# A change to a kernel

A Trainium2 kernel in raw Bass. Each change is traced through the code before it is run; then its result is given, and at the end why.

## The inputs

From the reference program:

~~~python
kernel_name = 'mk_gnn_ffn_d1_gnn_r16_0338d9'
~~~

The reference program's inputs, by name, type and shape:

~~~text
x: float32 [625, 768]
src: int32 [20000]
dst: int32 [20000]
L0_gnn_W1: float32 [768, 1024]
L0_gnn_a_src1: float32 [4, 256]
L0_gnn_a_dst1: float32 [4, 256]
L0_gnn_b1: float32 [1024]
L0_gnn_g1: float32 [1024]
L0_gnn_be1: float32 [1024]
L0_gnn_Wr1: float32 [768, 1024]
L0_gnn_br1: float32 [1024]
L0_gnn_W2: float32 [1024, 768]
L0_gnn_a_src2: float32 [1, 768]
L0_gnn_a_dst2: float32 [1, 768]
L0_gnn_b2: float32 [768]
L0_gnn_g2: float32 [768]
L0_gnn_be2: float32 [768]
L0_gnn_Wr2: float32 [1024, 768]
L0_gnn_br2: float32 [768]
L0_ffn_ln1_g: float32 [768]
L0_ffn_ln1_b: float32 [768]
L0_ffn_ln2_g: float32 [768]
L0_ffn_ln2_b: float32 [768]
L0_ffn_Wq: float32 [12, 768, 64]
L0_ffn_Wk: float32 [12, 768, 64]
L0_ffn_Wv: float32 [12, 768, 64]
L0_ffn_Wp: float32 [768, 768]
L0_ffn_bp: float32 [768]
L0_ffn_Wg: float32 [768, 8]
L0_ffn_W1: float32 [8, 768, 3072]
L0_ffn_b1: float32 [8, 3072]
L0_ffn_W2: float32 [8, 3072, 768]
L0_ffn_b2: float32 [8, 768]
~~~

## The kernel

This version passes the check below. Parts that the changes do not touch are left out, as marked.

~~~python
from contextlib import ExitStack
import concourse.bass as bass
from concourse import mybir
F32, F16, I32, U32 = mybir.dt.float32, mybir.dt.float16, mybir.dt.int32, mybir.dt.uint32
ACT = mybir.ActivationFunctionType
ALU = mybir.AluOpType
AX_X = mybir.AxisListType.X
BIG = 1e30
# ... lines 9 to 14 stand in the diff
    for t in range(T):
        plan += [(("xl1", t), "A"), (("count", t), "D")]
    for layer, heads in ((1, HEADS), (2, 1)):
        if layer == 2:
            for t in range(T + 1):
                if t < T:
                    plan.append((("h1T", t), "D"))
                if t >= 1:
                    plan.append((("xl2", t - 1), "A"))
        n = heads * T
        for i in range(n + 2):
            if i == 0:
                plan.append((("src_row", layer, 0), "A"))
            elif i % T == T - 2 and i // T + 1 < heads:
                plan.append((("src_row", layer, i // T + 1), "A"))
            if 1 <= i <= n:
# ... lines 31 to 42 stand in the diff
        if i < n:
            plan.append((("score", i), "D"))
        if 2 <= i < n + 2:
            plan.append((("attT", i - 2), "D"))
        if i >= 3:
            plan.append((("pv", i - 3), "D"))
    plan += [(("OT", t), "D") for t in range(T)]
    for t in range(T + 3):
        if t < T:
            plan.append((("proj", t), "D"))
        if 2 <= t < T + 2:
            plan.append((("h2T", t - 2), "A"))
        if t >= 3:
            plan.append((("gate", t - 3), "A"))
    plan += [(("rank",), "D"), (("ids",), "D")]
    return plan
def gnn_moe_kernel(nc, x, src, dst, g_W1, g_as1, g_ad1, g_b1, g_g1, g_be1, g_Wr1, g_br1, g_W2, g_as2, g_ad2,
                   g_b2, g_g2, g_be2, g_Wr2, g_br2, ln1_g, ln1_b, ln2_g, ln2_b, Wq, Wk, Wv, Wp, bp, Wg,
                   W1, b1, W2, b2, out):
    N, D = x.shape
    NE = src.shape[0]
    P = 125
    T = N // P
    HEADS, HID = g_as1.shape
    HC = HEADS * HID
    FH, _, HS = Wq.shape
    E, _, DF = W1.shape
    KD, KH = D // 128, HC // 128
    FC = FH * HS // 128
    G, J = 40, NE // (40 * P)
    assert T * P == N and G * J * P == NE and FC * 128 == FH * HS and HS == 64
    SCALE = float(D) ** -0.5
    EPS = 1e-5
# ... lines 76 to 78 left out
    assert CW == BANK and C % 2 == 0
    BR = 128
    NB = T + E - 1
    assert BR * T >= N
    plan = item_plan(T, HEADS, FH, FC)
# ... lines 84 to 89 left out
    NOWHERE = 2048
    assert N < NOWHERE
    with ExitStack() as ctx:
# ... lines 93 to 96 left out
        TW, XW, CWD = KH * (N + 1), T * D, T * N
        low = ctx.enter_context(nc.sbuf_tensor("low", [128, TW + 2 * XW + CWD], F32))
        psum = ctx.enter_context(nc.psum_tensor("psum", [128, SLOTS * SLOT], F32))
        def A(slot, at, n, parts=128):
            return area[0:parts, slot * SW + at:slot * SW + at + n]
        def v3(ap, a):
            return ap.rearrange("p (a b) -> p a b", a=a)
        T_ = low[:, 0:TW]
        X_ = low[0:P, TW:TW + XW]
        S_ = low[0:P, TW + XW:TW + 2 * XW]
        C_ = low[0:P, TW + 2 * XW:TW + 2 * XW + CWD]
        aT6 = v3(T_[:, 0:KD * N], KD)
        h1T = [v3(T_[:, q * KH * (N + 1) // 2:(q + 1) * KH * (N + 1) // 2].bitcast(F16), KH) for q in range(2)]
        tok = v3(X_, T)
        total = v3(S_, T)
# ... lines 112 to 115 left out
        def parts(slot, n):
            return [A(slot, q * n // 2, n // 2).bitcast(F16) for q in range(2)]
        SCALE_UP = 64.0
        staged = A(5, 0, KH * D)
        w2_parts, wr2_parts = parts(0, KH * D), parts(1, KH * D)
        row_a = [A(2, 0, HC, P), A(2, HC, HC, P)]
        AHEAD_G = 4
        oh_src = A(5, 0, AHEAD_G * J * NP // 2, P).bitcast(F16)
        oh_dst = A(5, AHEAD_G * J * NP // 2, AHEAD_G * J * 64, P).bitcast(F16)
        iota16 = A(2, 3556, 313, P).bitcast(F16)
        zero16 = A(2, 3869, BANK // 2).bitcast(F16)
# ... lines 127 to 129 left out
        agg2 = v3(A(2, 0, T * D, P), T)
        row1 = {n: A(3, i * HC, HC, P) for i, n in enumerate(("br1", "b1", "g1", "be1"))}
        row2 = {n: A(3, i * D, D, P) for i, n in enumerate(("br2", "b2", "g2", "be2"))}
        probT = [v3(A(3, 4096 + i * N, N, P), T) for i in range(2)]
        eT = A(3, 4096 + 2 * N, 2 * J * 2 * G, P).rearrange("p (a j g) -> p a j g", a=2, j=J)
        distance = A(2, 4125, NP // 2, P).bitcast(F16)
        xl1, xl2 = v3(A(4, 0, T * HC, P), T), v3(A(4, 0, T * D, P), T)
# ... lines 137 to 147 stand in the diff
        assert len(q_places) == 2 * FH and 19 * QW <= SW and 2 * KW + N + D + P + QW <= SW
        QT = [[v3(q_places[2 * h + part].bitcast(F16), T) for part in range(2)] for h in range(FH)]
        KT = [v3(A(3, part * KW, KW).bitcast(F16), FC) for part in range(2)]
        Vt = [v3(A(2, part * T * D // 2, T * D // 2, P).bitcast(F16), T) for part in range(2)]
        O = v3(A(0, 0, T * D, P), T)
        causal = A(3, 2 * KW, N, P)
        bp_row = A(3, 2 * KW + N, D, P)
        n1 = [low[0:P, TW + 2 * XW + q * D:TW + 2 * XW + (q + 1) * D] for q in range(4)]
        assert 4 * D <= CWD
        ROWS = 5
        abuf = [low[0:P, TW + 2 * XW + i * N:TW + 2 * XW + (i + 1) * N] for i in range(ROWS)]
        attT = [[v3(A(4, at + part * T * 64, T * 64, P).bitcast(F16), T) for part in range(2)]
# ... lines 160 to 164 left out
        assert 2 * KW + N + D + P + QW + 1 + CW <= SW and E * C == 48
        W1W, W2W = KD * CW // 2, CK * D // 2
        w1_s = [[v3(A(c, q * W1W, W1W).bitcast(F16), KD) for q in range(2)] for c in range(C)]
        w2_s = [[v3(A(c, 2 * W1W + q * W2W, W2W).bitcast(F16), CK) for q in range(2)] for c in range(C)]
        RING = 6
        raw = [low[:, at + q * W1W:at + (q + 1) * W1W] for at in (TW, TW + 2 * XW, TW + XW) for q in range(2)]
        assert W1W == W2W and 2 * W1W + D <= XW and 2 * W1W <= CWD
        y_o = low[:, TW + 2 * W1W:TW + 2 * W1W + D]
        xt = T_[:, 0:D]
        turned = v3(xt, KD)
        at_t = [D]
        def carve(n):
            at_t[0] += n
            assert at_t[0] <= 4400
            return T_[:, at_t[0] - n:at_t[0]]
        ht = [v3(carve(D // 2).bitcast(F16), KD) for _ in range(2)]
        hid = [carve(CW) for _ in range(2)]
        hidT = [[v3(carve(CW // 2).bitcast(F16), CK) for _ in range(2)] for _ in range(2)]
# ... lines 183 to 186 left out
        assert U % RING == 0
# ... lines 188 to 195 left out
        def small(parts, *shape, dt=F32):
# ... lines 197 to 199 left out
            v = smalls[0:parts, carved[0]:carved[0] + n]
            carved[0] += n
            assert carved[0] <= 528
            if dt is not F32:
                v = v.bitcast(dt)
            return v3(v, shape[0]) if len(shape) == 2 else v
        ident, ones = small(128, 128), small(128, 128)
# ... lines 207 to 212 stand in the diff
        wg_s = small(128, KD, E)
        token_id = small(P, T)
        tab = small(1, 4, NB, dt=I32)
        nblocks = small(1, 1, dt=I32)
        at3 = 4096 + 2 * N + 4 * J * G
# ... lines 218 to 220 left out
        assert at3 + 45 <= SW
        at2 = [5120]
        def scratch(parts, *shape):
            n = shape[0] * (shape[1] if len(shape) == 2 else 1)
            v = A(2, at2[0], n, parts)
            at2[0] += n
            assert at2[0] <= SW
# ... lines 228 to 233 left out
        before = A(3, 2 * KW + N + D, PP // 2, P).bitcast(F16)[:, 0:P]
        ones16 = scratch(P, PP // 2).bitcast(F16)[:, 0:P]
        sel16 = v3(scratch(P, T * E // 2).bitcast(F16), T)
        reached, here = scratch(P, T, NB + 1), scratch(P, T, NB)
        first_rows, row_in, block_of = scratch(P, NB + 1), scratch(P, T), scratch(P, T)
        iota128 = scratch(P, 64).bitcast(F16)
        here16 = v3(scratch(P, T * NB // 2).bitcast(F16), T)
        ids_f = scratch(128, NB)
        row_hot = v3(A(2, 0, T * 64, P).bitcast(F16), T)
        b2_parts = T_[0:112, 3760:3760 + D // 2].bitcast(F16)
        ids_all = T_[:, 3760 + D // 2:3760 + D // 2 + NB + 3].bitcast(U32)
        ids_now, ids_next = (T_[:, k:k + 1].bitcast(U32) for k in (3760 + D // 2 + NB + 3, 3760 + D // 2 + NB + 4))
        assert KD * (N + 1) <= 3760 and 3760 + D // 2 + NB + 5 <= 4400
        b1_parts = T_[0:112, 4400:4400 + CW // 2].bitcast(F16)
        b1_pick = T_[0:112, 4400 + CW // 2:4400 + CW // 2 + E * C // 2].bitcast(F16)
# ... lines 249 to 252 left out
        wq_in, wk_in, wv_in, wp_in, late_in = sem("wq_in"), sem("wk_in"), sem("wv_in"), sem("wp_in"), sem("late_in")
# ... lines 254 to 257 left out
        pstep = sem("pstep")
# ... lines 259 to 265 left out
        var_ok, rstd_ok = sem("var_ok"), sem("rstd_ok")
        ln_done = {n: sem(f"ln_{n}") for n in ("x0", "n1", "n2")}
        row_ok, pair_ok, neg_ok, exp_ok, prob_ok = (sem(n) for n in ("row_ok", "pair_ok", "neg_ok", "exp_ok", "prob_ok"))
        epi_a, epi_b, epi_c = sem("epi_a"), sem("epi_b"), sem("epi_c")
# ... lines 270 to 274 left out
        w_high, w_low = sem("w_high"), sem("w_low")
        h1_high, hT_high, hT_low, OT_high = sem("h1_high"), sem("hT_high"), sem("hT_low"), sem("OT_high")
# ... lines 277 to 297 left out
        def done(eng, name):
            eng.wait_ge(made, item[name] + 1)
        def was_emptied(eng, name):
            who, n = emptied[item[name]]
            eng.wait_ge(act_emptied if who == "A" else dve_emptied, n)
        def tview(name, k, n, parts=128):
# ... lines 304 to 310 left out
        PARTS = ((0, 0), (0, 1), (1, 0))
# ... lines 312 to 352 left out
        def _(sp):
            sp.dma_start(edge_i[:, 0, :], src.rearrange("(g n) -> g n", g=G)).then_inc(edges_in, 16)
            sp.dma_start(edge_i[:, 1, :], dst.rearrange("(g n) -> g n", g=G)).then_inc(edges_in, 16)
            for t in range(T):
                for r0, r1 in ((0, 112), (112, P)):
                    sp.dma_start(tok[r0:r1, t, :], x[t * P + r0:t * P + r1, :]).then_inc(x_in[t], 16)
# ... lines 359 to 369 left out
            sp.dma_start(v3(staged, KH), g_W2.rearrange("(k p) n -> p k n", p=128)).then_inc(w2g_in, 16)
            sp.wait_ge(g_low, 1)
            sp.dma_start(v3(staged, KH), g_Wr2.rearrange("(k p) n -> p k n", p=128)).then_inc(wr2g_in, 16)
            sp.wait_ge(epi_c, T)
            for n, a in (("br2", g_br2), ("b2", g_b2), ("g2", g_g2), ("be2", g_be2)):
                sp.dma_start(row2[n], bcast(a, P)).then_inc(rows2_in, 16)
# ... lines 376 to 384 left out
            for t in range(T):
                sp.dma_start(total[:, t, :], x[t * P:(t + 1) * P, :]).then_inc(x2_in, 16)
            sp.wait_ge(w_low, 1)
            load_heads(staged[:, 0:KD * D], Wq, wq_in)
            sp.wait_ge(epi_b, 2 * T)
# ... lines 390 to 395 left out
            for p0 in (0, 64):
                sp.dma_start(b2_rows[p0:p0 + E, :], b2).then_inc(late_in, 16)
# ... lines 398 to 400 left out
            for t in range(T):
                sp.wait_ge(ln_done["n2"], t + 1)
# ... lines 403 to 405 left out
                for r0, r1 in ((0, 112), (112, P)):
                    sp.dma_start(total_dram[t * P + r0:t * P + r1, :], total[r0:r1, t, :]).then_inc(total_out, 16)
# ... lines 408 to 428 left out
        def _(pool):
            n = [0]
            def link(ins):
                n[0] += 1
                ins.then_inc(pstep, 1)
                pool.wait_ge(pstep, n[0])
# ... lines 435 to 439 left out
            link(pool.memset(half, -0.5))
# ... lines 441 to 449 left out
            norms = [0]
            def inverse_root(t0, t1):
                norms[0] += 1
                pool.wait_ge(var_ok, norms[0])
                link(pool.tensor_scalar(rstd[:, t0:t1], mv[:, t0:t1, 1], EPS, None, ALU.add))
                pool.tensor_tensor(rstd[:, t0:t1], rstd[:, t0:t1], half[:, t0:t1], ALU.pow).then_inc(rstd_ok, 1)
            for t in range(T):
                inverse_root(t, t + 1)
            def split(loaded, n, whole, high_low):
                pool.wait_ge(loaded, n)
                link(pool.tensor_scalar(whole, whole, SCALE_UP, None, ALU.mult))
                link(pool.tensor_copy(high_low[0], whole))
                pool.tensor_tensor(high_low[1], whole, high_low[0], ALU.subtract).then_inc(weights_split, 1)
            inverse_root(0, T)
            pool.wait_ge(rows1_in, 64)
            for t in range(T):
                pool.wait_ge(epi_a, t + 1)
                link(pool.tensor_tensor(agg1[:, t, :], agg1[:, t, :], row1["g1"], ALU.mult))
# ... lines 468 to 482 stand in the diff
            pool.memset(q_places[-1], 0.0).then_inc(zeroed, 1)
            pool.wait_ge(w_low, 3)
            link(pool.memset(causal, 0.0))
            link(pool.affine_select(out=causal[:, N - P:N], in_=causal[:, N - P:N], compare_op=ALU.is_ge, fill=-BIG,
                                    base=0, pattern=[[-1, P]], channel_multiplier=1))
            pool.wait_ge(hT_low, T)
            link(pool.memset(ones16, 1.0))
            link(pool.memset(before, 1.0))
# ... lines 491 to 498 stand in the diff
                           allow_small_or_imprecise_dtypes=True))
            link(pool.iota(iota128, pattern=[[1, 128]], base=0, channel_multiplier=0,
                           allow_small_or_imprecise_dtypes=True))
            link(pool.iota(block_no, pattern=[[1, NB]], base=0, channel_multiplier=0, allow_small_or_imprecise_dtypes=True))
# ... lines 503 to 513 stand in the diff
            done(pool, ("proj", T - 1))
            link(pool.memset(xt, 0.0))
            pool.wait_ge(summed, T)
            link(pool.memset(y_o, 0.0))
            def fetch_tokens(column, copies):
                pool.tensor_copy(ids_next, column).then_inc(ids_copied, 1)
# ... lines 520 to 523 left out
            def fetch_rest(column, copies):
                pool.tensor_copy(ids_now, column).then_inc(ids_copied, 1)
                pool.wait_ge(ids_copied, copies)
                pool.sem_inc(go, 1)
                pool.indirect_dma_start(y_o, None, total_dram, bass.IndirectOffsetOnAxis(ap=ids_now, axis=0),
                                        bounds_check=N - 1, oob_is_err=False).then_inc(rest_in, 16)
            def send_rows():
                pool.indirect_dma_start(out, bass.IndirectOffsetOnAxis(ap=ids_now, axis=0), y_o, None,
# ... lines 532 to 534 left out
            fetch_tokens(ids_all[:, 1:2], 1)
# ... lines 536 to 539 left out
            fetch_tokens(ids_all[:, 2:3], 2)
            with pool.Fori(0, blocks) as b:
# ... lines 542 to 546 left out
                fetch_rest(ids_all[:, bass.ds(b + 1, 1)], b * 2 + 3)
                pool.wait_ge(ht_ok, b + 2)
                pool.sem_inc(go, 1)
                fetch_tokens(ids_all[:, bass.ds(b + 3, 1)], b * 2 + 4)
# ... lines 551 to 559 left out
        def _(act):
# ... lines 561 to 598 left out
            def graph_high(loaded, high_low):
                act.wait_ge(loaded, 16)
                act.activation(high_low[0], staged, ACT.Copy, scale=SCALE_UP).then_inc(g_high, 1)
            for layer, heads in ((1, HEADS), (2, 1)):
# ... lines 603 to 613 left out
                n, before_ = heads * T, 0 if layer == 1 else HEADS * T
                for i in range(n + 2):
                    g = before_ + i
                    def probT_copy():
                        if i >= 4:
                            done(act, ("agg", layer, i - 4))
                        copy(("probT", layer, i - 2), probT[i % 2], tview(("probT", layer, i - 2), T, P, P))
                    def source_row(h):
                        copy(("src_row", layer, h), src_row[h % 2], place(("src_row", layer, h), N, P))
                    if i < n:
# ... lines 624 to 626 left out
                        if t == 0:
                            was_emptied(act, ("src_row", layer, h))
                        if i >= 4:
                            done(act, ("probT", layer, i - 4))
# ... lines 631 to 638 left out
                    if i % T == T - 2 and i // T + 1 < heads:
                        source_row(i // T + 1)
            def V_high(t):
                done(act, ("V", t))
                act.activation(Vt[0][:, t, :], place(("V", t), D, P), ACT.Copy, scale=1.0 / SCALE_UP).then_inc(part_high, 1)
            def weights_high(loaded, whole, high_low):
                act.wait_ge(loaded, 16 * KD)
                act.activation(high_low[0], whole, ACT.Copy, scale=SCALE_UP).then_inc(w_high, 1)
# ... lines 647 to 655 stand in the diff
                raw_ = v3(hT_raw[t % 2], KD)
                for k in range(KD):
                    ins = act.activation(raw_[:, k, :], tview(("hT", t), KD, P)[:, k, :],
                                         ACT.Identity, scale=cols[:, 0, k:k + 1], bias=cols[:, 1, k:k + 1])
# ... lines 660 to 668 stand in the diff
                    weights_high(wk_in, wk_staged, wk_parts)
                done(act, ("QT", c))
                for q, rows in enumerate(HALVES):
                    ins = act.activation(QT[2 * c + q][0][rows, :, 0:P], v3(place(("QT", c), N), T)[rows], ACT.Copy,
                                         scale=1.0 / SCALE_UP)
                ins.then_inc(part_high, 1)
            for c in range(FC):
                done(act, ("KT", c))
                act.activation(KT[0][:, c, 0:N], place(("KT", c), N), ACT.Copy, scale=1.0 / SCALE_UP).then_inc(part_high, 1)
            n = T * FH
            act.wait_ge(zeroed, 2)
            for i in range(n + 3):
                if 2 <= i < n + 2:
                    if i >= 4:
                        done(act, ("pv", i - 4))
                    k = (i - 2) // FH + 1
                    done(act, ("attT", i - 2))
                    act.activation(attT[i % 2][0][:, 0:k, 0:P], tview(("attT", i - 2), k, P, P),
                                   ACT.Copy).then_inc(part_high, 1)
                if i < n:
                    was_emptied(act, ("score", i))
                    if i >= 4:
                        was_emptied(act, ("pv", i - 4))
# ... lines 692 to 695 left out
            for t in range(T):
                done(act, ("OT", t))
                act.activation(OT[0][:, :, t * P:(t + 1) * P], tview(("OT", t), KD, P), ACT.Copy).then_inc(OT_high, 1)
# ... lines 699 to 746 left out
        def _(dve):
            n = [0]
            def link(ins):
                n[0] += 1
                ins.then_inc(step, 1)
                dve.wait_ge(step, n[0])
# ... lines 753 to 757 left out
            norms = [0]
            def moments(view, width, t0=0, t1=T):
                for t in range(t0, t1):
                    for q in range(2):
                        ins = dve.bn_stats(stats[:, t, 6 * q:6 * q + 6], view[:, t, q * width // 2:(q + 1) * width // 2])
                link(ins)
                for t in range(t0, t1):
                    ins = dve.bn_aggr(mv[:, t, :], stats[:, t, :])
                ins.then_inc(var_ok, 1)
                norms[0] += 1
            def variance(view, width, t0=0, t1=T):
                moments(view, width, t0, t1)
                dve.wait_ge(rstd_ok, norms[0])
            def normal(out_, in_, t):
                return dve.tensor_scalar(out_, in_, mv[:, t, 0:1], rstd[:, t:t + 1], ALU.subtract, ALU.mult)
# ... lines 773 to 801 left out
            for t in range(T + 1):
# ... lines 803 to 805 left out
                if t >= 1:
                    dve.wait_ge(rstd_ok, t)
                    normal(tok[:, t - 1, :], tok[:, t - 1, :], t - 1).then_inc(ln_done["x0"], 1)
# ... lines 809 to 811 left out
            def attention_values(layer, t, heads, width, xl, rows):
                was_emptied(dve, (f"xl{layer}", t))
                for h in range(heads):
                    for q, (row, a, sign) in enumerate(zip(rows, (a_src, a_dst), (1.0, -1.0))):
                        junk = TW + (2 * h + q) * width
                        ins = dve.tensor_tensor_reduce(low[0:P, junk:junk + width], xl[:, t, h * width:(h + 1) * width],
                                                       row[:, h * width:(h + 1) * width], sign, 0.0, ALU.mult,
                                                       ALU.add, a[:, t, h:h + 1])
                link(ins)
            for d in range(T):
# ... lines 822 to 837 left out
                done(dve, ("count", d))
                emptied_by(("count", d), dve.tensor_copy(counts[:, d, :], place(("count", d), N, P)))
                was_emptied(dve, ("count", d))
                diag = counts[:, d, P * d:P * d + P]
                dve.tensor_tensor(diag, diag, ident[0:P, 0:P], ALU.add).then_inc(counted, 1)
            diag_src = low[0:P, TW + XW + CWD:TW + XW + CWD + N]
            def source_diagonals(layer, h):
                if (layer, h) != (1, 0):
                    done(dve, ("src_row", *((layer, h - 1) if h else (1, HEADS - 1))))
                for t in range(T):
# ... lines 848 to 854 stand in the diff
                    g = before_ + i
                    if i < n_:
                        dve.wait_ge(pair_ok, g + 1)
                        z = zbuf[g % 4]
                        link(dve.scalar_tensor_tensor(out=z, in0=z, scalar=0.2, in1=z, op0=ALU.mult, op1=ALU.min))
                        dve.tensor_tensor_reduce(z, z, absent[:, i % T, :], 1.0, 3e38, ALU.add, ALU.min,
                                                 negm[:, g % 4:g % 4 + 1]).then_inc(neg_ok, 1)
                        if i % T == 1 and i // T + 1 < heads:
                            source_diagonals(layer, i // T + 1)
                    if 1 <= i <= n_:
                        dve.wait_ge(exp_ok, g)
                        z, t = zbuf[(g - 1) % 4], (i - 1) % T
                        q = slice((g - 1) % 4, (g - 1) % 4 + 1)
                        dve.tensor_tensor_reduce(z, z, counts[:, t, :], 1.0, 1e-16, ALU.mult, ALU.add,
                                                 rsum[:, q]).then_inc(prob_ok, 1)
                    if 2 <= i < n_ + 2:
                        dve.wait_ge(prob_ok, g - 1)
                        q = slice((g - 2) % 4, (g - 2) % 4 + 1)
                        dve.reciprocal(rinv[:, q], rsum[:, q]).then_inc(inverted, 1)
                    if i >= 3:
                        dve.wait_ge(inverted, g - 2)
                        h, t = divmod(i - 3, T)
                        q = slice((g - 3) % 4, (g - 3) % 4 + 1)
                        done(dve, ("agg", layer, i - 3))
# ... lines 879 to 884 stand in the diff
            graph_attention(1, HEADS, HID, agg1, row1["b1"])
            variance(agg1, HC)
            for t in range(T):
                normal(agg1[:, t, :], agg1[:, t, :], t).then_inc(epi_a, 1)
            def graph_low(n, high_low):
                dve.wait_ge(g_high, n)
                dve.scalar_tensor_tensor(out=high_low[1], in0=staged, scalar=SCALE_UP, in1=high_low[0], op0=ALU.mult,
                                         op1=ALU.subtract).then_inc(g_low, 1)
            graph_low(1, w2_parts)
            for t in range(T):
                done(dve, ("res1", t))
                emptied_by(("res1", t), dve.tensor_tensor(res1[:, t, :], place(("res1", t), HC, P), row1["br1"], ALU.add))
                dve.wait_ge(epi_b, t + 1)
                was_emptied(dve, ("res1", t))
                dve.scalar_tensor_tensor(out=res1[:, t, :], in0=agg1[:, t, :], scalar=0.0, in1=res1[:, t, :],
                                         op0=ALU.max, op1=ALU.add).then_inc(epi_c, 1)
            for t in range(T):
                columns = slice(t * P, (t + 1) * P)
                dve.wait_ge(h1_high, t + 1)
                emptied_by(("h1T", t), dve.tensor_tensor(h1T[1][:, :, columns], tview(("h1T", t), KH, P),
                                                         h1T[0][:, :, columns], ALU.subtract))
                if t == 2:
                    graph_low(2, wr2_parts)
            dve.wait_ge(arows2_in, 32)
# ... lines 909 to 918 stand in the diff
                                         op1=ALU.subtract).then_inc(w_low, 1)
            def hT_lows(t):
                dve.wait_ge(hT_high, t + 1)
                columns = slice(t * P, (t + 1) * P)
                dve.tensor_tensor(hT[1][:, :, columns], v3(hT_raw[t % 2], KD), hT[0][:, :, columns],
# ... lines 924 to 930 stand in the diff
                    op0=ALU.mult, op1=ALU.add))
                dve.wait_ge(epi_b, T + t + 1)
# ... lines 933 to 956 stand in the diff
                dve.wait_ge(part_high, T + c + 1)
                for q, rows in enumerate(HALVES):
                    hi_, lo_ = QT[2 * c + q]
                    ins = dve.scalar_tensor_tensor(
                        out=lo_[rows, :, 0:P], in0=v3(place(("QT", c), N), T)[rows], scalar=1.0 / SCALE_UP,
                        in1=hi_[rows, :, 0:P], op0=ALU.mult, op1=ALU.subtract)
                emptied_by(("QT", c), ins)
            for c in range(FC):
                dve.wait_ge(part_high, T + FC + c + 1)
                emptied_by(("KT", c), dve.scalar_tensor_tensor(
                    out=KT[1][:, c, 0:N], in0=place(("KT", c), N), scalar=1.0 / SCALE_UP, in1=KT[0][:, c, 0:N],
                    op0=ALU.mult, op1=ALU.subtract))
# ... lines 969 to 971 left out
            for i in range(n_ + 3):
                if i < n_:
                    w = (i // FH + 1) * P
                    done(dve, ("score", i))
                    if i >= ROWS:
                        done(dve, ("attT", i - ROWS))
                    emptied_by(("score", i), dve.tensor_tensor_reduce(
                        abuf[i % ROWS][:, 0:w], place(("score", i), w, P), causal[:, N - w:N], -SCALE, 3e38,
                        ALU.add, ALU.min, negm[:, i % 4:i % 4 + 1]))
                if 2 <= i < n_ + 2:
                    if i >= 4:
                        done(dve, ("pv", i - 4))
                    k = (i - 2) // FH + 1
                    hi_, lo_ = attT[i % 2]
                    dve.wait_ge(part_high, 2 * FC + T + i - 1)
                    emptied_by(("attT", i - 2), dve.tensor_tensor(lo_[:, 0:k, 0:P], tview(("attT", i - 2), k, P, P),
                                                                  hi_[:, 0:k, 0:P], ALU.subtract))
# ... lines 989 to 1002 left out
                emptied_by(("OT", t), dve.tensor_tensor(OT[1][:, :, columns], tview(("OT", t), KD, P),
                                                        OT[0][:, :, columns], ALU.subtract))
            dve.wait_ge(b2_high, 1)
            dve.tensor_tensor(b2_parts[64:64 + E], b2_rows[64:64 + E], b2_parts[64:64 + E], ALU.subtract).then_inc(b1_ok, 1)
            dve.wait_ge(b1_high, 1)
            dve.tensor_tensor(b1_parts[64:112], b1_rows[64:112], b1_parts[64:112], ALU.subtract).then_inc(b1_ok, 1)
            dve.tensor_tensor(b1_pick, ident[0:112, 0:E * C], ident[0:112, 64:112], ALU.add).then_inc(b1_ok, 1)
            dve.wait_ge(late_in, LATE)
            for t in range(T):
# ... lines 1012 to 1018 left out
                normal(n2[:, t, :], tok[:, t, :], t).then_inc(ln_done["n2"], 1)
                dve.tensor_tensor(total[:, t, :], total[:, t, :], tok[:, t, :], ALU.add).then_inc(summed, 1)
# ... lines 1021 to 1053 left out
            dve.tensor_tensor(here16, here, by_token(token_id, NB), ALU.mult).then_inc(spots_ok, 1)
# ... lines 1055 to 1062 left out
            dve.tensor_copy(ids_all[:, 1:NB + 1], ids_f).then_inc(ids_ok, 1)
# ... lines 1064 to 1076 left out
            def low_part(a, b, u):
                high_, low_ = unit_parts(u)
                dve.wait_ge(high_ok, a * U + (u + 1))
                dve.tensor_tensor(low_, raw_view(u), high_, ALU.subtract).then_inc(low_ok, 1)
# ... lines 1081 to 1086 left out
            def tokens_low(b):
                dve.wait_ge(hthi_ok, b + 1)
                dve.tensor_tensor(ht[1], turned, ht[0], ALU.subtract).then_inc(ht_ok, 1)
# ... lines 1090 to 1092 left out
            def block_steps(b, e, s_):
                if s_ == 3:
                    turn_in(b + 1)
                if 1 <= s_ <= C:
                    c = s_ - 1
                    dve.wait_ge(hidhi_ok, b * C + (c + 1))
                    dve.tensor_tensor(hidT[c % 2][1], v3(psum[:, (2 + c % 2) * BANK:(3 + c % 2) * BANK], CK),
                                      hidT[c % 2][0], ALU.subtract).then_inc(hid_relu, 1)
                    if c == C - 1:
                        tokens_low(b + 1)
            def block_end(b):
                dve.wait_ge(hid_used, b * C + 2 * C)
                dve.wait_ge(rest_in, b * 16 + 16)
                dve.tensor_tensor(v3(y_o, 2), v3(psum[:, 4 * BANK:6 * BANK], 2)[:, :, 0:D // 2], v3(y_o, 2),
                                  ALU.add).then_inc(y_cp, 1)
# ... lines 1108 to 1110 left out
        def _(pe):
            def turn(name, k, tile):
                free(pe, name)
                w = tile.shape[-1] // k
                parts = tile.shape[0]
# ... lines 1116 to 1119 left out
            def product(name, k, left, right, width, parts):
                free(pe, name)
                at = 0
                while at < width:
                    w = min(BANK, width - at)
                    for q in range(k):
                        ins = pe.matmul(place(name)[0:parts, at:at + w], left(q), right(q)[:, at:at + w],
                                        start=(q == 0), stop=(q == k - 1))
                    at += w
                ins.then_inc(made, 1)
# ... lines 1130 to 1138 left out
            for t in range(T):
                pe.wait_ge(ln_done["x0"], t + 1)
# ... lines 1141 to 1163 left out
            def graph_attention(layer, heads, width, xl):
                n_, before_ = heads * T, 0 if layer == 1 else HEADS * T
                for i in range(n_ + 2):
                    if i == 0 or (i % T == T - 2 and i // T + 1 < heads):
                        name = ("src_row", layer, (i + 2) // T)
                        free(pe, name)
                        pe.wait_ge(row_ok, (i + 2) // T + 1 + (HEADS if layer == 2 else 0))
                        for c0, c1 in [(t * P, (t + 1) * P) for t in range(T - 1)] + [(N - P, BANK), (BANK, N)]:
                            ins = pe.matmul(place(name)[0:P, c0:c1], ones[0:P, 0:P],
                                            low[0:P, TW + XW + CWD + c0:TW + XW + CWD + c1], start=True, stop=True)
                        ins.then_inc(made, 1)
                    if 1 <= i <= n_:
                        pe.wait_ge(prob_ok, before_ + i)
                        turn(("probT", layer, i - 1), T, zbuf[(before_ + i - 1) % 4])
                    if i >= 2:
                        h = (i - 2) // T
                        was_emptied(pe, ("probT", layer, i - 2))
                        product(("agg", layer, i - 2), T, lambda k: probT[i % 2][:, k, :],
                                lambda k: xl[:, k, h * width:(h + 1) * width], width, P)
            graph_attention(1, HEADS, HID, xl1)
            pe.wait_ge(wr1g_in, 16)
            for t in range(T):
                product(("res1", t), KD, lambda k: aT6[:, k, t * P:(t + 1) * P], lambda k: wr1_g[:, k, :], HC, P)
            pe.wait_ge(g_low, 1)
            def by_h1(name, t, high_low):
                product((name, t), 3 * KH, lambda k: h1T[PARTS[k % 3][0]][:, k // 3, t * P:(t + 1) * P],
                        lambda k: v3(high_low[PARTS[k % 3][1]], KH)[:, k // 3, :], D, P)
            for t in range(T + 1):
                if t < T:
                    pe.wait_ge(epi_c, t + 1)
                    turn(("h1T", t), KH, res1[:, t, :])
                if t >= 1:
                    was_emptied(pe, ("h1T", t - 1))
# ... lines 1197 to 1212 stand in the diff
                        lambda k: v3(high_low[PARTS[k % 3][0]], KD)[:, k // 3, c * 128:(c + 1) * 128],
                        lambda k: hT[PARTS[k % 3][1]][:, k // 3, 0:N], N, 128)
            pe.wait_ge(w_low, 2)
            for c in range(FC):
                turned_product("QT", c, wq_parts)
            pe.wait_ge(w_low, 3)
            for c in range(FC):
                turned_product("KT", c, wk_parts)
            was_emptied(pe, ("QT", FC - 1))
            was_emptied(pe, ("KT", FC - 1))
# ... lines 1223 to 1229 left out
            for i in range(n_ + 3):
                if i < n_:
                    t, h = divmod(i, FH)
                    product(("score", i), 3, lambda k: QT[h][PARTS[k][0]][:, t, :],
                            lambda k: KT[PARTS[k][1]][:, h // 2, :], (t + 1) * P, 128)
# ... lines 1235 to 1238 left out
                if i >= 3:
                    t, h = divmod(i - 3, FH)
                    if i == 3:
                        was_emptied(pe, ("V", T - 1))
                    was_emptied(pe, ("attT", i - 3))
                    product(("pv", i - 3), 3 * (t + 1), lambda k: attT[(i - 3) % 2][PARTS[k % 3][0]][:, k // 3, :],
                            lambda k: Vt[PARTS[k % 3][1]][:, k // 3, h * HS:(h + 1) * HS], HS, 128)
            was_emptied(pe, ("pv", n_ - 1))
            for t in range(T):
                turn(("OT", t), KD, O[:, t, :])
# ... lines 1249 to 1251 left out
            for t in range(T + 3):
# ... lines 1253 to 1255 left out
                if 2 <= t < T + 2:
                    pe.wait_ge(ln_done["n2"], t - 1)
# ... lines 1258 to 1343 left out
def kernel(**inputs):
# ... lines 1345 to 1350 left out
    for name in _INS:
        a = _np.ascontiguousarray(inputs[name])
        arrays[f"in_{name}_dram"] = a
        args.append(nc.dram_tensor(f"in_{name}_dram", a.shape, _mybir.dt.from_np(a.dtype), kind="ExternalInput").ap())
    for i, (shape, dtype) in enumerate(_OUTS):
        dt = _mybir.dt.from_np(_np.dtype(dtype))
        args.append(nc.dram_tensor(f"out_{i}_dram", shape, dt, kind="ExternalOutput").ap())
# ... lines 1358 to 1361 left out
~~~

## The check

Each version is built for the chip and then run in the instruction-level simulator with its race detector on. The run must end, and the outputs must be finite and agree with the reference within bounds. A version can fail by a data race, a semaphore race, a deadlock, NaN or inf, wrong values, a read of memory that it has not written, or a refusal by the build. The simulator fills memory that was never written with NaN and refuses most reads of bytes that still belong to an earlier tile. The race detector takes semaphore waits and drains, with what follows from them, as order. Queue order serves between TensorE's matmuls and transposes, except in the row-tile case below; on another engine it does not order a compute instruction's write after an earlier compute instruction's read, whatever the distance. It also counts as data races, when nothing orders them, two engines on one PSUM bank and 32-partition quadrant, reads included; two matmuls from different row tiles of one tiling mode into one bank and quadrant; and two Pool instructions in which different Q7 cores both read or both write the same 16 partitions, the cores being counted from each operand's start partition. A wait on an engine's compute instruction covers its earlier compute instructions. Most reads of SBUF or PSUM bytes last written under another tensor's name are refused, padding included.

## Change 1, to the kernel above

~~~diff
--- before.py
+++ after.py
@@ -9,6 +9,8 @@
 BANK = 512
 SLOT = 2 * BANK
 SLOTS = 4
+NORM_ORDER = (("res2", 0), ("res2", 1), ("hT", 0), ("res2", 2), ("V", 0), ("hT", 1), ("res2", 3), ("hT", 2),
+              ("res2", 4), ("V", 1), ("hT", 3), ("V", 2), ("hT", 4), ("V", 3), ("V", 4))
 def item_plan(T, HEADS, FH, FC):
     plan = [(("edges",), "D"), (("bounds",), "D")]
     plan += [(("x0T", t), "AD"[t % 2]) for t in range(T)]
@@ -31,12 +33,9 @@
                 plan.append((("probT", layer, i - 1), "A"))
             if i >= 2:
                 plan.append((("agg", layer, i - 2), "D"))
-        plan += [((f"res{layer}", t), "D") for t in range(T)]
-    for t in range(T + 1):
-        if t < T:
-            plan.append((("hT", t), "A"))
-        if t >= 1:
-            plan.append((("V", t - 1), "D"))
+        if layer == 1:
+            plan += [(("res1", t), "D") for t in range(T)]
+    plan += [(name, "A" if name[0] == "hT" else "D") for name in NORM_ORDER]
     plan += [(("QT", c), "D") for c in range(FC)] + [(("KT", c), "D") for c in range(FC)]
     n = T * FH
     for i in range(n + 3):
@@ -137,11 +136,14 @@
         src_row = [A(4, T * HC, N, P), A(3, 4096 + 2 * N, N, P)]
         res1 = v3(A(4, 0, T * HC, P), T)
         row_a2 = [A(2, 4096, D, P), A(2, 4096 + D, D, P)]
-        wv_parts, wq_parts, wk_parts, wp_parts = (parts(s, KD * D) for s in (0, 4, 1, 1))
+        wv_parts, wk_parts, wp_parts = (parts(s, KD * D) for s in (0, 1, 1))
+        wq_parts = [T_[:, q * KD * D // 2:(q + 1) * KD * D // 2].bitcast(F16) for q in range(2)]
         wk_staged = A(3, 0, KD * D)
         hT_raw = [A(2, T * D + q * KD * P, KD * P) for q in range(2)]
         wp_staged = [A(4, 2 * T * 128, KD * D // 2), A(0, T * D, KD * D // 2)]
-        hT = OT = [v3(T_[:, q * KD * (N + 1) // 2:(q + 1) * KD * (N + 1) // 2].bitcast(F16), KD) for q in range(2)]
+        OT = [v3(T_[:, q * KD * (N + 1) // 2:(q + 1) * KD * (N + 1) // 2].bitcast(F16), KD) for q in range(2)]
+        hT = [v3(A(4, q * KD * (N + 1) // 2, KD * (N + 1) // 2).bitcast(F16), KD) for q in range(2)]
+        assert KD * (N + 1) <= KD * D and T == 5
         QW, KW = T * 64, FC * NP // 2
         q_places = ([A(5, i * QW, QW) for i in range(19)] + [A(4, KD * D + i * QW, QW) for i in range(4)] +
                     [A(3, 2 * KW + N + D + P, QW)])
@@ -207,6 +209,7 @@
         stats, mv = small(P, T, 12), small(P, T, 2)
         rstd, half = small(P, T), small(P, T)
         a_src, a_dst = small(P, T, HEADS), small(P, T, HEADS)
+        rstd_twice, scale_square = a_src[:, :, 0], a_src[:, :, 1]
         big = small(P, 1)
         negm, rsum, rinv = small(P, 4), small(P, 4), small(P, 4)
         cols = small(128, 4, KD)
@@ -468,15 +471,26 @@
                 pool.tensor_tensor(agg1[:, t, :], agg1[:, t, :], row1["be1"], ALU.add).then_inc(epi_b, 1)
             pool.wait_ge(rows2_in, 64)
             link(pool.tensor_tensor(row2["be2"], row2["be2"], row2["br2"], ALU.add))
-            inverse_root(0, T)
             for t in range(T + 1):
                 if t < T:
-                    pool.wait_ge(epi_a, T + t + 1)
-                    link(pool.tensor_tensor(agg2[:, t, :], agg2[:, t, :], row2["g2"], ALU.mult))
-                    pool.tensor_tensor(agg2[:, t, :], agg2[:, t, :], row2["be2"], ALU.add).then_inc(epi_b, 1)
+                    inverse_root(t, t + 1)
                 if t >= 1:
-                    inverse_root(t - 1, t)
-                    inverse_root(t - 1, t)
+                    pool.wait_ge(epi_a, T + t)
+                    link(pool.tensor_tensor(agg2[:, t - 1, :], agg2[:, t - 1, :], row2["g2"], ALU.mult))
+                    pool.tensor_tensor(agg2[:, t - 1, :], agg2[:, t - 1, :], row2["be2"], ALU.add).then_inc(epi_b, 1)
+            def inverse_root_twice(t):
+                norms[0] += 1
+                pool.wait_ge(var_ok, norms[0])
+                var, once, twice, square = mv[:, t, 1:2], rstd[:, t:t + 1], rstd_twice[:, t:t + 1], scale_square[:, t:t + 1]
+                link(pool.tensor_scalar(once, var, EPS, None, ALU.add))
+                link(pool.tensor_tensor(once, once, half[:, t:t + 1], ALU.pow))
+                link(pool.tensor_tensor(square, once, once, ALU.mult))
+                link(pool.tensor_tensor(square, square, var, ALU.mult))
+                link(pool.tensor_scalar(square, square, EPS, None, ALU.add))
+                link(pool.tensor_tensor(square, square, half[:, t:t + 1], ALU.pow))
+                pool.tensor_tensor(twice, once, square, ALU.mult).then_inc(rstd_ok, 1)
+            for t in range(T):
+                inverse_root_twice(t)
             pool.wait_ge(w_low, 2)
             link(pool.memset(A(5, 0, 19 * QW), 0.0))
             link(pool.memset(A(4, KD * D, 4 * QW), 0.0))
@@ -491,8 +505,6 @@
             link(pool.affine_select(out=before, in_=before, compare_op=ALU.is_gt, fill=0.0,
                                     base=0, pattern=[[1, P]], channel_multiplier=-1))
             link(pool.memset(zero8, 0.0))
-            link(pool.memset(ids_all, NOWHERE))
-            link(pool.memset(ids_now, NOWHERE))
             link(pool.iota(token_id, pattern=[[P, T]], base=-NOWHERE, channel_multiplier=1,
                            allow_small_or_imprecise_dtypes=True))
             link(pool.iota(first_rows, pattern=[[BR, NB + 1]], base=0, channel_multiplier=0,
@@ -503,11 +515,13 @@
             link(pool.iota(iota8, pattern=[[1, E]], base=0, channel_multiplier=0, allow_small_or_imprecise_dtypes=True))
             pool.iota(desc8, pattern=[[-1, E]], base=E, channel_multiplier=0,
                       allow_small_or_imprecise_dtypes=True).then_inc(consts, 1)
-            done(pool, ("QT", FC - 1))
+            done(pool, ("KT", FC - 1))
             pool.memset(A(4, 0, 2 * T * 128, P), 0.0).then_inc(zeroed, 1)
             for q in range(2):
                 rows = slice(q * KD * D // 2, (q + 1) * KD * D // 2)
                 split(wp_in, 32, wp_staged[q], [part[:, rows] for part in wp_parts])
+            link(pool.memset(ids_all, NOWHERE))
+            link(pool.memset(ids_now, NOWHERE))
             pool.memset(b2_parts, 0.0).then_inc(zeroed, 1)
             for t in range(T):
                 inverse_root(t, t + 1)
@@ -647,9 +661,7 @@
             done(act, ("agg", 2, T - 1))
             weights_high(wv_in, staged[:, 0:KD * D], wv_parts)
             act.wait_ge(small_in, 80)
-            for t in range(T):
-                if t == 2:
-                    weights_high(wq_in, staged[:, 0:KD * D], wq_parts)
+            def hT_high_part(t):
                 done(act, ("hT", t))
                 if t >= 2:
                     act.wait_ge(hT_low, t - 1)
@@ -660,9 +672,14 @@
                 emptied_by(("hT", t), ins)
                 was_emptied(act, ("hT", t))
                 act.activation(hT[0][:, :, t * P:(t + 1) * P], raw_, ACT.Copy).then_inc(hT_high, 1)
-                if t >= 1:
-                    V_high(t - 1)
-            V_high(T - 1)
+            for name, t in NORM_ORDER:
+                if name == "hT":
+                    hT_high_part(t)
+                if name == "V":
+                    V_high(t)
+                if (name, t) == ("res2", T - 1):
+                    done(act, ("res2", T - 1))
+                    weights_high(wq_in, staged[:, 0:KD * D], wq_parts)
             act.wait_ge(zeroed, 1)
             for c in range(FC):
                 if c == 1:
@@ -848,7 +865,7 @@
                     ins = dve.tensor_scalar(diag_src[:, t * P:(t + 1) * P], ident[0:P, 0:P], a_src[:, t, h:h + 1],
                                             None, ALU.mult)
                 ins.then_inc(row_ok, 1)
-            def graph_attention(layer, heads, width, agg, bias_row):
+            def graph_attention(layer, heads, width, agg, bias_row, behind=None):
                 n_, before_ = heads * T, 0 if layer == 1 else HEADS * T
                 source_diagonals(layer, 0)
                 for i in range(n_ + 3):
@@ -879,6 +896,8 @@
                         emptied_by(("agg", layer, i - 3), dve.scalar_tensor_tensor(
                             out=agg[:, t, h * width:(h + 1) * width], in0=place(("agg", layer, i - 3), width, P),
                             scalar=rinv[:, q], in1=bias_row[:, h * width:(h + 1) * width], op0=ALU.mult, op1=ALU.add))
+                        if behind:
+                            behind(t)
                 was_emptied(dve, ("agg", layer, n_ - 1))
             dve.wait_ge(rows1_in, 64)
             dve.wait_ge(absent_ok, T)
@@ -909,10 +928,17 @@
             for t in range(T):
                 attention_values(2, t, 1, D, xl2, row_a2)
             dve.wait_ge(rows2_in, 64)
-            graph_attention(2, 1, D, agg2, row2["b2"])
-            variance(agg2, D)
-            for t in range(T):
+            first_norm = norms[0]
+            def normal2(t):
+                dve.wait_ge(rstd_ok, first_norm + t + 1)
                 normal(agg2[:, t, :], agg2[:, t, :], t).then_inc(epi_a, 1)
+            def behind2(t):
+                if t >= 1:
+                    normal2(t - 1)
+                was_emptied(dve, ("agg", 2, t))
+                moments(agg2, D, t, t + 1)
+            graph_attention(2, 1, D, agg2, row2["b2"], behind2)
+            normal2(T - 1)
             def weights_low(n, whole, high_low):
                 dve.wait_ge(w_high, n)
                 dve.scalar_tensor_tensor(out=high_low[1], in0=whole, scalar=SCALE_UP, in1=high_low[0], op0=ALU.mult,
@@ -924,7 +950,7 @@
                                   ALU.subtract).then_inc(hT_low, 1)
             weights_low(1, staged[:, 0:KD * D], wv_parts)
             dve.wait_ge(x2_in, 16 * T)
-            for t in range(T):
+            def residual_norm(t):
                 done(dve, ("res2", t))
                 emptied_by(("res2", t), dve.scalar_tensor_tensor(
                     out=total[:, t, :], in0=place(("res2", t), D, P), scalar=1.0 / SCALE_UP, in1=total[:, t, :],
@@ -933,24 +959,32 @@
                 was_emptied(dve, ("res2", t))
                 link(dve.tensor_tensor(total[:, t, :], agg2[:, t, :], total[:, t, :], ALU.add))
                 variance(total, D, t, t + 1)
-                link(normal(tok[:, t, :], total[:, t, :], t))
-                variance(tok, D, t, t + 1)
                 if t >= 4:
                     done(dve, ("hT", t - 4))
-                normal(n1[t % 4], tok[:, t, :], t).then_inc(ln_done["n1"], 1)
-                if t >= 2:
-                    hT_lows(t - 2)
+                dve.tensor_scalar(n1[t % 4], total[:, t, :], mv[:, t, 0:1], rstd_twice[:, t:t + 1], ALU.subtract,
+                                  ALU.mult).then_inc(ln_done["n1"], 1)
+                normal(tok[:, t, :], total[:, t, :], t)
             def V_low(t):
                 dve.wait_ge(part_high, t + 1)
                 emptied_by(("V", t), dve.scalar_tensor_tensor(
                     out=Vt[1][:, t, :], in0=place(("V", t), D, P), scalar=1.0 / SCALE_UP, in1=Vt[0][:, t, :],
                     op0=ALU.mult, op1=ALU.subtract))
-            hT_lows(T - 2)
-            for t in range(T):
-                V_low(t)
-                if t == 1:
-                    hT_lows(T - 1)
-                    weights_low(2, staged[:, 0:KD * D], wq_parts)
+            for t in (0, 1):
+                residual_norm(t)
+            hT_lows(0)
+            residual_norm(2)
+            V_low(0)
+            hT_lows(1)
+            residual_norm(3)
+            hT_lows(2)
+            residual_norm(4)
+            V_low(1)
+            weights_low(2, staged[:, 0:KD * D], wq_parts)
+            hT_lows(3)
+            V_low(2)
+            hT_lows(4)
+            V_low(3)
+            V_low(4)
             for c in range(FC):
                 if c == 1:
                     weights_low(3, wk_staged, wk_parts)
@@ -1197,16 +1231,16 @@
                     by_h1("xl2", t - 1, w2_parts)
             graph_attention(2, 1, D, xl2)
             pe.wait_ge(g_low, 2)
-            for t in range(T):
-                by_h1("res2", t, wr2_parts)
-            pe.wait_ge(w_low, 1)
-            for t in range(T + 1):
-                if t < T:
+            for name, t in NORM_ORDER:
+                if name == "res2":
+                    by_h1("res2", t, wr2_parts)
+                if name == "hT":
                     pe.wait_ge(ln_done["n1"], t + 1)
                     turn(("hT", t), KD, n1[t % 4])
-                if t >= 1:
-                    pe.wait_ge(hT_low, t)
-                    product(("V", t - 1), 3 * KD, lambda k: hT[PARTS[k % 3][0]][:, k // 3, (t - 1) * P:t * P],
+                if name == "V":
+                    pe.wait_ge(w_low, 1)
+                    pe.wait_ge(hT_low, t + 1)
+                    product(("V", t), 3 * KD, lambda k: hT[PARTS[k % 3][0]][:, k // 3, t * P:(t + 1) * P],
                             lambda k: v3(wv_parts[PARTS[k % 3][1]], KD)[:, k // 3, :], D, P)
             def turned_product(name, c, high_low):
                 product((name, c), 3 * KD,
~~~

### Trace

1. The diff, hunk by hunk.
 - `NORM_ORDER`: 15 items over res2, hT and V, read by the plan, ACT and PE.
 - `item_plan`: res2 leaves the layer loop; the hT/V interleave is replaced.
 - Buffers: `wq_parts` moves from slot 4 to `T_`; `hT` moves from `T_` to slot 4; `OT` stays in `T_`; one new assert.
 - `rstd_twice` and `scale_square` alias `a_src[:, :, 0]` and `a_src[:, :, 1]`.
 - Pool: per-tile layer-2 norm, then `inverse_root_twice`.
 - Pool: `ids_all`/`ids_now` memsets go later; the QT wait becomes a KT wait.
 - ACT: `hT_high_part`, driven by `NORM_ORDER`.
 - DVE: `behind` hook; `residual_norm` with one moment set; new interleave.
 - PE: the same interleave.

2. Sizes. `len(q_places) == 2 * FH` with 19+4+1 places gives FH=12, so FC=6. `KD * (N + 1) <= 3760` with P=125, T=5, N=625 gives KD at most 6. FH\*HS=768 agrees with D=768. The new assert is 3756 <= 4608, true. `b1_pick` ends at 4400+256+24=4680 inside `T_`, so `wq_parts` (0..4608) fits. No new space is taken.

3. PSUM slots. With res2=r, hT=h, the items are r0 r1 h0 r2 V0 h1 r3 h2 r4 V1 h3 V2 h4 V3 V4. The counts in `emptied` follow plan order per engine. DVE empties r0 r1 r2 V0 r3 r4 V1 V2 V3 V4 in code order; ACT empties h0..h4. Both match the plan. V is read by ACT too, but DVE `V_low` waits `part_high` first, so one empty count covers both readers and the two engines do not share a bank at once.

4. Can the three programs lock? PE h0 needs n1 count 1, from `residual_norm(0)`. DVE `hT_lows(0)` after rn1 needs ACT h0, needs PE h0: met. PE r2 precedes V0; its slot's agg item is emptied. V0 needs `hT_low` 1 and r0 emptied: met. h1 needs n1 count 2 and r1 emptied. DVE `V_low(0)` needs ACT `V_high(0)`, which follows h0. r3 reuses h0's slot; h2 reuses r2's; r4 reuses V0's, emptied before rn4. rn4 waits `done(dve, ("hT", 0))`, long met. ACT then does wq, needing r4 made and the DMA that `w_low` 1 releases, then V1 with `hT_low` 2. Then h3 needs n1 count 4 and r3 emptied; V2 needs `hT_low` 3, given by `hT_lows(2)` before rn4. h4 needs n1 count 5 and r4 emptied; ACT h4 waits `hT_low` 3; V3 needs 4, V4 needs 5. No cycle.

5. Norm counters. DVE made T+1=6 moment calls, so `first_norm` is 6. `behind2(0)` raises `var_ok` to 7; Pool `inverse_root(0)` raises `rstd_ok` to 7. `behind2(1)` waits 7, normalises tile 0 (`epi_a` 6), then raises `var_ok` to 8. Pool trip 1 takes `var_ok` 8 before waiting `epi_a` 6. In the last trip, `normal2(4)` waits 11, which Pool gave at t=4; Pool then sees `epi_a` 10 and raises `epi_b` to 10. rn0 raises `var_ok` to 12 and waits 12, met by `inverse_root_twice(0)`. The counts agree.

6. Do the overlapped layer-2 norms race? `was_emptied(dve, ("agg", 2, t))` precedes `bn_stats` on `agg2[t]`; `link` completes that read before `normal2(t)` writes in place. `bn_aggr` feeds Pool through `var_ok`. Pool changes only tile t-1 after its `epi_a`, and rn reads it after `epi_b` T+t+1. Closed.

7. `a_src` alias: the last reader in layer 2 is `source_diagonals(2, 0)` on DVE. Pool writes only after `var_ok` 12, posted by DVE after all of layer 2 was consumed. Each [P,1] column is written before rn reads it, since `variance` waits `rstd_ok`. Both pointer scalars are fp32, which the Trainium skill's VectorE page requires to share a dtype.

8. Arithmetic: once=(v+e)^-1/2; the second variance is v\*once²; square=(v\*once²+e)^-1/2; twice=once\*square. The first norm's mean is zero, so (x-m)\*twice is the double norm. Dependent Pool steps are linked. Closed.

9. `tok` is now written without `link`. The Trainium skill's VectorE page warns that a same-engine read after write needs a semaphore. The later reader is the n2 phase. Before it, DVE waits `done(dve, ("score", 0))`, which PE reaches after `was_emptied(pe, ("QT", FC - 1))`, a DVE increment later than the write. That covers it.

10. `Vt` and `agg2` share slot 2, 0..3840, and V now starts before all residuals are done. `V_high(0)` writes 0..384, in `agg2[0]`; it follows `hT_low` 1, after rn1. `V_low(0)` writes 1920..2304, in `agg2[2]` (1536..2304); it follows rn2, whose read was linked. `V_high(1)` writes 384..768. `V_low(1)` writes 2304..2688, in `agg2[3]`, after rn4. `V_high(4)` ends at 1920. `V_low(4)` ends at 3840, in `agg2[4]`, after rn4. All safe.

11. `hT` in slot 4, 0..3756, over `xl2`. ACT's first write follows `done(act, ("hT", 0))`, after PE's last agg; DVE's reads of `xl2` fed `row_ok` earlier. `q_places` begin at 4608, so Pool's memset after `w_low` 2 misses `hT`, though `w_low` 2 now comes before `hT_lows(3)`. The `attT` memset 0..1280 now waits KT FC-1, the last reader.

12. `wp_staged[0]` is slot 4, 1280..3584, now over `hT`. The SP wait for that load is left out. In the earlier code Pool waited only QT and `wp_in` 32 before splitting into `wp_parts`, the same bytes as `wk_parts` that KT reads. So at least one of the two wp loads must already stand behind KT. Whether both do is not printed; if slot 4's load waits only on QT, it would race with KT reading `hT`. It remains a residual risk.

13. `wq_parts` in `T_` over h1T: ACT waits `done(act, ("res2", T - 1))`, the last PE reader, before writing; DVE's low part waits `w_high`. `ids_all` (4144 up) and `b2_parts` (3760..4144) now lie inside `wq_parts`. Their memsets come after `done(pool, ("KT", FC - 1))`. `b1_parts` starts at 4400; its high part is not in the printed ACT lines up to the KT loop, so it falls at 692 or later, after KT.

14. Does DVE's `ids_all` write still follow the moved memset? The memset is linked before Pool's last `inverse_root` loop, whose `rstd_ok` DVE awaits in the n2 norms. Yes.

15. Weighing: no cycle, counts agree, and every visible overlap has a wait. The riskiest new access is `hT` in slot 4 against later users, closed for `attT` by `done(pool, ("KT", FC - 1))` and, for the wp load, by inference only. A pass is forecast; a data race there is the alternative.

Verdict before the run: it passes the check (chance of passing: 83 in 100).

### Result

The version passed the check. It also gave the right result on a Trainium2 chip.

## Why change 1 passed

A near version failed with a data race:

~~~text
RaceCondition: Single-core race (core 0)
READ(low) without proper synchronization with prior op WRITE(low) which is Pool instruction #103, but this READ is only synchronized with Pool instructions through #96.
Prior Instruction I-621 :  PL Memset wait:S[pstep]>=69 out=[dt.uint32@low_set+4144:[[15813, 128], [1, 15]]] mode=Const constant=2048  update:S[pstep]++1
Current Instruction I-6600 :  PE Matmult out=[dt.float32@psum_set+2048:[[4096, 128], [1, 512]]] in=[dt.float16@area_set+51656:[[73728, 128], [1, 512]], dt.float16@low_set+8192:[[31626, 128], [1, 128]]] start_tensor_calc=False stop_tensor_calc=False tile_size=(128, 128) tile_position=(0, 0) 
~~~

From that version to this one:

~~~diff
--- before.py
+++ after.py
@@ -506,6 +506,4 @@
                                     base=0, pattern=[[1, P]], channel_multiplier=-1))
             link(pool.memset(zero8, 0.0))
-            link(pool.memset(ids_all, NOWHERE))
-            link(pool.memset(ids_now, NOWHERE))
             link(pool.iota(token_id, pattern=[[P, T]], base=-NOWHERE, channel_multiplier=1,
                            allow_small_or_imprecise_dtypes=True))
@@ -523,4 +521,6 @@
                 rows = slice(q * KD * D // 2, (q + 1) * KD * D // 2)
                 split(wp_in, 32, wp_staged[q], [part[:, rows] for part in wp_parts])
+            link(pool.memset(ids_all, NOWHERE))
+            link(pool.memset(ids_now, NOWHERE))
             pool.memset(b2_parts, 0.0).then_inc(zeroed, 1)
             for t in range(T):
~~~

The tightest place is `wq_parts`, moved into `T_`. With KD = 6 and D = 768 its second half takes words 2304 to 4608. `ids_all` (15 words from 4144), `ids_now` and `b2_parts` (3760 to 4144) lie inside it. PE reads those weights until the last QT product. The version holds because the two NOWHERE memsets now stand after `done(pool, ("KT", FC - 1))`. PE makes KT after QT, so the wait covers every QT read.

In the near version the memsets stood before that wait, behind `pool.wait_ge(hT_low, T)`, which says nothing of QT. The message names the pair: a Pool memset of constant 2048 at 4144, 15 columns, and a matmul reading fp16 from 8192, which is words 4096 to 4160. In the low half that is k = 4, c = 4 of QT; the other operand, 51656, is block 4 of `hT[0]` in slot 4. The PE read was ordered only through Pool #96, not #103.

The rule, from the check and the message, is that two engines' accesses to the same bytes, at least one of them a write, need an order that follows from semaphore waits or drains. Before the change `wq_parts` stood in slot 4 and `hT` in `T_` ended at 3756, below 3760, so early memsets touched nothing live.

The trace in hindsight. The forecast was right. Step 13 decided it: it put `ids_all` and `b2_parts` inside `wq_parts` and closed both with `done(pool, ("KT", FC - 1))`, the order the near version lacked for the `ids_all` and `ids_now` memsets. Step 15 ranked `hT` in slot 4 as riskier, but the near run broke on the pair of step 13. Step 12 rested on left-out SP waits and an inference about the wp loads; the pass shows no race there in the simulator. Step 13's placing of the `b1_parts` write and step 14's n2 norms also rested partly on lines left out.

To carry over. When a buffer moves into a region that was partly free, list every small tensor carved from that region and check that each early memset of one waits for the moved buffer's last reader.
